# A change to a kernel

A Trainium2 kernel in raw Bass. Each change is traced through the code before it is run; then its result is given, and at the end why.

## The inputs

The reference program's inputs, by name, type and shape:

~~~text
L0_attn_x: float32 [4, 1024, 128]
L0_attn_Wq: float32 [128, 128]
L0_attn_bq: float32 [128]
L0_attn_Wk: float32 [128, 128]
L0_attn_bk: float32 [128]
L0_attn_Wv: float32 [128, 128]
L0_attn_bv: float32 [128]
L0_attn_Wo: float32 [128, 128]
L0_attn_bo: float32 [128]
L0_ffn_centroids: float32 [8, 128]
L0_ffn_ln_g: float32 [8, 128]
L0_ffn_ln_b: float32 [8, 128]
L0_ffn_W1: float32 [8, 128, 512]
L0_ffn_b1: float32 [8, 512]
L0_ffn_W2: float32 [8, 512, 128]
L0_ffn_b2: float32 [8, 128]
L1_attn_Wq: float32 [128, 1024]
L1_attn_Wk: float32 [128, 1024]
L1_attn_Wv: float32 [128, 1024]
L1_attn_Wproj: float32 [1024, 128]
L1_attn_q_rms_w: float32 [64]
L1_attn_k_rms_w: float32 [64]
L1_attn_omega: float32 [16]
L1_attn_u: float32 [16, 64]
L1_ffn_w1_w: float32 [512, 128]
L1_ffn_w1_s: float32 [512]
L1_ffn_w2_w: float32 [512, 128]
L1_ffn_w2_s: float32 [512]
L1_ffn_h1_w: float32 [512, 512]
L1_ffn_h1_s: float32 [512]
L1_ffn_h2_w: float32 [512, 512]
L1_ffn_h2_s: float32 [512]
L1_ffn_w3_w: float32 [128, 512]
L1_ffn_w3_s: float32 [128]
~~~

## The kernel

This version passes the check below. Parts that the changes do not touch are left out, as marked.

~~~python
from contextlib import ExitStack
from itertools import chain
import numpy as np
import concourse.bass as bass
from concourse import mybir
from concourse.alu_op_type import AluOpType as ALU
ACT = mybir.ActivationFunctionType
AX = mybir.AxisListType
F32 = mybir.dt.float32
F32R = mybir.dt.float32r
BF16 = mybir.dt.bfloat16
P = 128
BANK = 512
CHUNK = 512
TILES = CHUNK // P
EPS = 1e-5
POS = 64
MAXROW = 68
MASKED = -1e30
LOWEST = -3e38
class Lane:
    def __init__(self, nc, engine, name, per):
        self.sem, self.engine, self.per, self.base, self.n = nc.alloc_semaphore(name), engine, per, per, 0
# ... lines 24 to 34 left out
def settle(*lanes):
    found, said = [x.n for x in lanes], [x.per for x in lanes]
# ... lines 37 to 39 left out
    for n, _ in enumerate(main):
# ... lines 41 to 45 left out
    for _ in side:
        pass
def barrier(nc):
    nc.all_engine_barrier()
def sbuf(nc, ctx, name, shape, dt=F32):
    return ctx.enter_context(nc.sbuf_tensor(name, shape, dt))
def attention(nc, ps, const, tag, qh, ql, kh, kl, extra, v_of, y_of, groups, heads, seq):
    NB = 4
    W = seq
    IT = seq // P
    HC = seq // BANK
    two = ql is not None and heads == 2
    wide = P // heads
    R = 4 * heads if heads > 2 else 12
    units = [(c, j) for c in range(HC) for j in range((c + 1) * BANK // P)]
    U = len(units) * heads
    assert U % R == 0 and HC == 2 and groups % NB == 0
    RING = 3
    rows = [(t, j0) for t in range(IT) for j0 in range(0, (t + 1) * P, BANK)]
    CH = len(rows) * heads
    assert CH % RING == 0 and U % RING == 0
    n_load = len(qh) + len(kh) + 1 + len(extra) + (len(ql) + len(kl) if two else 0)
    with ExitStack() as ctx:
        QA = [sbuf(nc, ctx, f"{tag}QA{b}", [P, heads, W], F32R) for b in range(NB)]
        KA = [sbuf(nc, ctx, f"{tag}KA{b}", [P, heads, W], F32R) for b in range(NB)]
        QB = [sbuf(nc, ctx, f"{tag}QB{b}", [P, heads, W], F32R) for b in range(NB)] if two else None
        KB = [sbuf(nc, ctx, f"{tag}KB{b}", [P, heads, W], F32R) for b in range(NB)] if two else None
        V = [sbuf(nc, ctx, f"{tag}V{b}", [P, IT, P]) for b in range(NB)]
        prob = sbuf(nc, ctx, f"{tag}prob", [P, R, BANK])
        mx = sbuf(nc, ctx, f"{tag}mx", [P, 2, heads, IT])
        mx2 = sbuf(nc, ctx, f"{tag}mx2", [P, 2, heads, IT // 2])
        negT = sbuf(nc, ctx, f"{tag}negT", [heads * IT, NB, P], F32R)
        spare = sbuf(nc, ctx, f"{tag}spare", [P, RING])
        if two:
            sums = sbuf(nc, ctx, f"{tag}sums", [P, HC, heads, BANK])
        else:
            den = sbuf(nc, ctx, f"{tag}den", [P, BANK])
        rec = sbuf(nc, ctx, f"{tag}rec", [P, TILES * heads])
# ... lines 84 to 88 left out
        O = ps[:, 6, :]
# ... lines 90 to 101 left out
        summed = nc.alloc_semaphore(f"{tag}_summed")
# ... lines 103 to 108 left out
        stored = [nc.alloc_semaphore(f"{tag}_stored{c}") for c in range(HC)]
# ... lines 110 to 121 left out
        def load(g, b, first=True, second=True):
            parts = []
            if first:
                parts += [(QA, r, s) for r, s in qh] + [(KA, r, s) for r, s in kh]
                if two:
                    parts += [(QB, r, s) for r, s in ql] + [(KB, r, s) for r, s in kl]
            if second:
                parts += [(KA if k else QA, r, s) for k, r, s in extra]
            for buf, (r0, r1), src in parts:
                nc.sync.dma_start(buf[b][r0:r1, :, :].bitcast(F32), src(g)).then_inc(ld[b], 16)
            if first:
                nc.sync.dma_start(V[b][:, :, :], v_of(g)).then_inc(ld[b], 16)
        def loaded(engine, r, b):
            engine.wait_ge(ld[b], (r + 1) * 16 * n_load)
        def maxima(g, r, b, h, t, j0):
# ... lines 137 to 143 left out
            j1 = min((t + 1) * P, j0 + BANK)
            s = S1[k % RING]
            diag = j1 == (t + 1) * P
            nc.tensor.matmul(s[:, 0:j1 - j0], QA[b][:, h, t * P:(t + 1) * P], KA[b][:, h, j0:j1], start=True, stop=True).then_inc(s1_full, 1)
            nc.vector.wait_ge(s1_full, n + 1)
            if diag:
                nc.vector.memset(spare[:, k % RING:k % RING + 1], 0.0)
                nc.vector.tensor_tensor_reduce(s[:, 0:j1 - j0], s[:, 0:j1 - j0], const["mask_ij"][:, BANK - (j1 - j0):BANK],
                                               1.0, LOWEST, ALU.add, ALU.max, mx[:, b % 2, h, t:t + 1]).then_inc(s1_free, 1)
            else:
                to = mx2[:, b % 2, h, t - IT // 2:t - IT // 2 + 1]
                nc.vector.tensor_reduce(to, s[:, 0:j1 - j0], axis=AX.X, op=ALU.max).then_inc(s1_free, 1)
        def turn_maxima(g, b, ahead):
            nc.vector.wait_ge(s1_free, (g + 1) * CH + RING)
            upper = mx[:, b % 2, :, IT // 2:IT]
            nc.vector.tensor_tensor(upper, upper, mx2[:, b % 2, :, :], ALU.max).then_inc(mx_done, 1)
            nc.tensor.wait_ge(mx_done, g + 1)
            if ahead:
                nc.tensor.wait_ge(s1_free, (g + 1) * CH + RING + 1)
            nc.tensor.transpose(S1[0][0:heads * IT, 0:P], mx[:, b % 2, :, :].rearrange("p h t -> p (h t)"), const["ident"][:, :]).then_inc(t_full, 1)
            nc.vector.wait_ge(t_full, g + 1)
            nc.vector.tensor_scalar(negT[:, b, :], S1[0][0:heads * IT, 0:P], -1.0, None, ALU.mult).then_inc(neg_full, 1)
            nc.sync.wait_ge(neg_full, g + 2)
            nc.sync.dma_start(QA[b][MAXROW:MAXROW + 1, :, :].bitcast(F32), negT[:, b, :].bitcast(F32)).then_inc(row_full[b], 16)
# ... lines 168 to 170 left out
        def exponentials(g, r, b, u, h):
            c, j = units[u]
            k = u * heads + h
            n = g * U + k
            if k == 0:
                nc.tensor.wait_ge(row_full[b], (r + 1) * 16)
            off = max(0, j * P - c * BANK)
            i0, i1 = c * BANK + off, (c + 1) * BANK
            s = S2[k % RING][:, off:BANK]
            diag = j * P >= c * BANK
            nc.tensor.wait_ge(p_full, n + 1)
            added = diag and not two
            last = nc.tensor.matmul(s, KA[b][:, h, j * P:(j + 1) * P], QA[b][:, h, i0:i1], start=True, stop=not (two or added))
            if two:
                last = nc.tensor.matmul(s, KB[b][:, h, j * P:(j + 1) * P], QB[b][:, h, i0:i1], start=False, stop=True)
            if added:
                last = nc.tensor.matmul(S2[k % RING][:, off:off + P], const["identb"][:, :], const["mask_ji_add"][:, :],
                                        start=False, stop=True)
            last.then_inc(s2_full, 1)
            if diag and not added:
                nc.vector.wait_ge(s2_full, n + 1)
                tile = s[:, 0:P]
                nc.vector.tensor_tensor(tile, tile, const["mask_ji"][:, :], ALU.min).then_inc(s2_masked, 1)
                nc.scalar.wait_ge(s2_masked, masks_before(g, u) + h + 1)
            else:
                nc.scalar.wait_ge(s2_full, n + 1)
            nc.scalar.wait_ge(p_free, n + 1)
            if two:
                nc.scalar.wait_ge(summed, n + 1)
            nc.scalar.activation(prob[:, k % R, off:BANK], s, ACT.Exp).then_inc(p_full, 1)
        def add_up(g, u, h):
            c, j = units[u]
            k = u * heads + h
            off = max(0, j * P - c * BANK)
            pool, total = nc.gpsimd, sums[:, c, h, :]
            if j == 0:
                if h == 0:
                    pool.wait_ge(d_turned, g * HC + c + 1)
                pool.wait_ge(p_full, g * U + k + 1 + RING)
                pool.tensor_tensor(total, prob[:, k % R, :], const["zero"][:, :], ALU.add).then_inc(summed, 1)
                return
            pool.wait_ge(p_full, g * U + k + 1 + RING)
            pool.wait_ge(summed, g * U + k + R - heads + 1)
            pool.tensor_tensor(total[:, off:BANK], total[:, off:BANK], prob[:, k % R, off:BANK], ALU.add).then_inc(summed, 1)
        def values(g, b, u):
            c, j = units[u]
            off = max(0, j * P - c * BANK)
            first, final = j == 0, u + 1 == len(units) or units[u + 1][0] != c
            if first:
                nc.tensor.wait_ge(o_done, g * HC + c + 1)
            nc.tensor.wait_ge(p_full, g * U + (u + 1) * heads + RING)
            for h in range(heads):
                k = u * heads + h
                last = nc.tensor.matmul(O[h * wide:(h + 1) * wide, off:BANK], V[b][:, j, h * wide:(h + 1) * wide],
                                        prob[:, k % R, off:BANK], start=first, stop=final)
            last.then_inc(p_free, heads)
        def copy_den(g, c):
            if two:
                return
            done = sum(1 for x in units if x[0] <= c) * heads
            nc.scalar.wait_ge(p_free, g * U + done + R)
            nc.scalar.activation(den[:, :], O, ACT.Copy).then_inc(d_copied, 1)
        def turn_den(g, c):
            if two:
                nc.tensor.wait_ge(summed, g * U + sum(1 for x in units if x[0] <= c) * heads + R)
# ... lines 236 to 239 left out
                        last = nc.tensor.matmul(D[:, n:n + 1], sums[:, c, h, t * P:(t + 1) * P], const["ones"][:, 0:1], start=True, stop=True)
# ... lines 241 to 243 left out
                    last = nc.tensor.matmul(D[:, t * heads:(t + 1) * heads], den[:, t * P:(t + 1) * P], const["pick"][:, 0:heads],
                                            start=True, stop=True)
            last.then_inc(d_turned, 1)
            nc.vector.wait_ge(d_turned, g * HC + c + 1 + DA)
            nc.vector.reciprocal(rec[:, :], D[:, 0:TILES * heads]).then_inc(r_full, 1)
            nc.vector.wait_ge(r_full, (g * HC + c) * 2 + 1)
            nc.vector.tensor_copy(recw[:, :, :], rec[:, :].unsqueeze(2).to_broadcast([P, TILES * heads, wide])).then_inc(r_full, 1)
        def spread(g, c):
# ... lines 252 to 254 left out
                last = nc.tensor.matmul(D[:, t * P:(t + 1) * P], lhs, const["ident"][:, :], start=True, stop=True)
            last.then_inc(rb_full, 1)
            nc.scalar.wait_ge(rb_full, g * HC + c + 1)
            nc.scalar.activation(recb[:, :], D, ACT.Copy).then_inc(rb_copied, 1)
        def normalise(g, c):
            nc.vector.wait_ge(rb_copied, g * HC + c + 1)
            nc.vector.wait_ge(stored[c], (g + 1) * 16)
            nc.vector.tensor_tensor(oT[:, c, :], O, recb[:, :], ALU.mult).then_inc(o_done, 1)
            nc.sync.wait_ge(o_done, g * HC + c + 2)
            nc.sync.dma_start(y_of(g, c), oT[:, c, :]).then_inc(stored[c], 16)
# ... lines 265 to 321 left out
        def step(g, r, b, r1, r2, more, most):
            b1, b2 = (b + 1) % NB, (b + 2) % NB
            ahead = Maxima(g + 2, r2, b2, most, more)
# ... lines 325 to 327 left out
        def load_when_free(g, b):
            nc.sync.wait_ge(p_free, (g - NB + 1) * U + R)
            load(g, b)
        for b in range(NB):
            n = n_zero = 0
            load(b, b, second=False)
            for buf, pos, engine, copy in ((QA, const["qpos"], nc.vector, nc.vector.tensor_copy), (KA, const["kpos"], nc.gpsimd, nc.scalar.copy)):
                for h in range(heads):
                    copy(buf[b][POS:P, h, :], pos[POS:P, :]).then_inc(setup[b], 1)
                    n += 1
                if not two:
                    engine.memset(buf[b][32:POS, :, :].bitcast(F32), 0.0).then_inc(setup[b], 1)
                    n += 1
                    for h in range(0, heads, 2):
                        nc.scalar.dma_start(buf[b][24:32, h:h + 2, :].bitcast(F32), const["zeros"].partition_broadcast(8)).then_inc(zeroed[b], 16)
                        n_zero += 16
            nc.sync.wait_ge(setup[b], n)
            if n_zero:
                nc.sync.wait_ge(zeroed[b], n_zero)
            load(b, b, first=False)
        nc.vector.sem_inc(neg_full, 1)
        Maxima(0, 0, 0, turn=False).give(1)
        ahead = Maxima(1, 0, 1)
        ahead.give(RING / CH)
        block(0, 0, 0, 0, None, ahead, RING / CH, 1)
        body = groups // NB
        with nc.Fori(0, body - 1) as it:
            nc.disable_value_cache = True
            for b in range(NB):
                g = it * NB + b
                step(g, it, b, it + (b + 1) // NB, it + (b + 2) // NB, True, True)
                load_when_free(g + NB, b)
        for b in range(NB):
            step((body - 1) * NB + b, body - 1, b, body - 1, body - 1, b < 3, b < 2)
        for n in range(lag + 2):
            for action, of_before, x in plan(0, n):
                if of_before:
                    do(action, groups - 1, NB - 1, 1, x)
# ... lines 366 to 371 stand in the diff
        V.did(nc.vector.bn_stats(stats[:, t, :], x[:, t, :]))
    V.need(nc.vector, V.n)
    nc.vector.memset(spare[:, 0:1], 0.0)
    for t in range(TILES):
        V.did(nc.vector.bn_aggr(mv[:, t, :], stats[:, t, :]))
    varied = V.n
    yield
    V.need(nc.scalar, varied)
    root = A.did(nc.scalar.activation(rstd[:, :], mv[:, :, 1], ACT.Sqrt, bias=eps[:, 0:1]))
    yield
    A.need(nc.vector, root)
    V.did(nc.vector.reciprocal(rstd[:, :], rstd[:, :]))
    V.need(nc.vector, V.n)
    for t in range(TILES):
        V.did(nc.vector.tensor_scalar(out[:, t, :], x[:, t, :], mv[:, t, 0:1], rstd[:, t:t + 1],
                                      ALU.subtract, ALU.mult))
    return V.n
def at_once(steps):
    while True:
        try:
            next(steps)
        except StopIteration as end:
            return end.value
def turn(nc, T, A, src, bank, dst, ident):
    for t in range(TILES):
        last = nc.tensor.transpose(bank[:, t * P:(t + 1) * P], src[:, t, :], ident)
# ... lines 398 to 400 left out
def project0(nc, ps, const, ins, scr, tokens, heads):
# ... lines 402 to 404 left out
    with ExitStack() as ctx:
# ... lines 406 to 414 left out
        sem = lambda n: nc.alloc_semaphore(f"p0_{n}")
        w_in, x_in, stored = sem("w_in"), [sem("x_in0"), sem("x_in1")], [sem("stored0"), sem("stored1")]
        turned = sem("turned")
        xT_full = sem("xT_full")
        product = sem("product")
        qk_full = sem("qk_full")
        high_full = sem("high_full")
        v_full = sem("v_full")
        low_full = sem("low_full")
        scaled = sem("scaled")
# ... lines 425 to 428 left out
        def load(c, r, p):
            nc.sync.wait_ge(turned, c + 1)
            nc.sync.dma_start(x[:, p, :, :], ins["x"][bass.ds(c * CHUNK, CHUNK), :].rearrange("(t p) d -> p t d", p=P)).then_inc(x_in[p], 16)
        def transpose(c, r, p):
            nc.tensor.wait_ge(x_in[p], r * 16 + 16)
            nc.tensor.wait_ge(xT_full, c + 1)
            for t in range(TILES):
                last = nc.tensor.transpose(ps[:, p, t * P:(t + 1) * P], x[:, p, t, :], const["ident"][:, :])
            last.then_inc(turned, 1)
            nc.scalar.wait_ge(turned, c + 3)
            nc.scalar.wait_ge(product, c * 6 + 6)
            nc.scalar.activation(xT[:, p, :], ps[:, p, :], ACT.Copy).then_inc(xT_full, 1)
        def project(c, r, p):
# ... lines 442 to 448 left out
            nc.scalar.wait_ge(stored[p], (r + 1) * 16 * STORES)
# ... lines 450 to 453 left out
            for n in range(2):
                nc.scalar.wait_ge(qk_full, c * 2 + n + 3)
                nc.scalar.activation(high[:, p, n, :], full[:, p, n, :], ACT.Copy).then_inc(high_full, 1)
            nc.vector.wait_ge(stored[p], (r + 1) * 16 * STORES)
            for t in range(TILES):
                nc.vector.wait_ge(product, c * 6 + t + 15)
                nc.vector.tensor_tensor(v[:, p, t, :], ps[:, 4 + t, :], bv[:, :], ALU.add).then_inc(v_full, 1)
# ... lines 461 to 463 left out
        def store(c, r, p):
            at = bass.ds(c * CHUNK, CHUNK)
            nc.sync.wait_ge(v_full, c * 4 + 8)
            nc.sync.wait_ge(low_full, c * 2 + 6)
            nc.sync.dma_start(scr["v0"][at, :].rearrange("(t p) n -> p t n", p=P), v[:, p, :, :]).then_inc(stored[p], 16)
            for n, name in enumerate(("q0", "k0")):
                nc.sync.dma_start(scr[name][0, :, at], high[:, p, n, :].bitcast(F32)).then_inc(stored[p], 16)
                nc.sync.dma_start(scr[name][1, :, at], low[:, p, n, :].bitcast(F32)).then_inc(stored[p], 16)
# ... lines 472 to 479 left out
        nc.vector.tensor_scalar(bq[:, :], bq[:, :], scale, None, ALU.mult).then_inc(scaled, 1)
# ... lines 481 to 493 left out
        for p in range(2):
            nc.sync.wait_ge(stored[p], 16 * STORES * (chunks // 2 + 1))
        barrier(nc)
def middle(nc, ps, const, ins, scr, tokens, experts, hidden, heads, dim):
# ... lines 498 to 500 left out
    HD = heads * dim
    PAIRS = HD // P
    with ExitStack() as ctx:
# ... lines 504 to 515 left out
        G = sbuf(nc, ctx, "mG", [P, heads])
        om, om1, slopes = (sbuf(nc, ctx, f"m{n}", [P, heads]) for n in ("om", "om1", "slopes"))
        iota = sbuf(nc, ctx, "miota", [P, TILES, experts])
        eps, spare = sbuf(nc, ctx, "meps", [P, 1]), sbuf(nc, ctx, "mspare", [P, 1])
# ... lines 520 to 538 left out
        sem = lambda n: nc.alloc_semaphore(f"m_{n}")
        w_first, w_expert, w_rest, c_in, j_in = sem("w_first"), sem("w_expert"), sem("w_rest"), sem("c_in"), sem("j_in")
        out_x, out_g, out_v, out_qk = sem("out_x"), sem("out_g"), sem("out_v"), sem("out_qk")
        s0, s1 = sem("setup_v"), sem("setup_a")
# ... lines 543 to 558 left out
        def prepare():
# ... lines 560 to 575 left out
            nc.sync.dma_start(scr["ku"], usq[:, :]).then_inc(w_rest, 16)
            nc.sync.wait_ge(w_rest, n_rest + 16)
            nc.sync.dma_start(sq[:, 0:HD], scr["ku"].rearrange("h d -> (h d)").partition_broadcast(P)).then_inc(w_rest, 16)
# ... lines 579 to 586 left out
            nc.scalar.activation(om1[:, :], om1[:, :], ACT.Exp, scale=-1.0).then_inc(s1, 1)
# ... lines 588 to 594 left out
        ident = const["ident"][:, :]
# ... lines 596 to 602 left out
        def load(c, T, V, A):
            at = bass.ds(c * CHUNK, CHUNK)
            for lane in (T, V, A):
                lane.need(nc.sync, lane.n)
            nc.sync.dma_start(y[:, :, :], scr["y0"][:, at].rearrange("(k p) n -> p k n", p=P)).then_inc(c_in, 16)
            nc.sync.dma_start(x[:, :, :], ins["x"][at, :].rearrange("(t p) d -> p t d", p=P)).then_inc(c_in, 16)
# ... lines 609 to 724 left out
        def after(c, T, V, A):
            at = bass.ds(c * CHUNK, CHUNK)
# ... lines 727 to 737 left out
            def multiply(k):
                t, kind = items[k]
# ... lines 740 to 742 left out
                bank = 3 + k % 2 * 2
# ... lines 744 to 759 left out
            def reduce(k):
                t, kind = items[k]
# ... lines 762 to 768 left out
            def scale(k):
                t, kind = items[k]
# ... lines 771 to 784 left out
            def transpose(k, half):
                t, kind = items[k]
                if kind == 2:
                    return
                V.need(nc.tensor, out_at[k][1])
                if evac:
                    V.need(nc.tensor, evac[-1])
                else:
                    A.need(nc.tensor, zc)
                for m in range(4):
                    b = half * 4 + m
                    last = nc.tensor.transpose(ps[:, 7, m * P:(m + 1) * P], qk[:, kind, b * P:(b + 1) * P], ident)
                turned[k] = T.did(last)
                if kind == 0 and half == 0:
                    nc.vector.wait_ge(out_qk, c * 64 * TILES + (t + 1) * 64)
                    nc.scalar.wait_ge(out_qk, c * 64 * TILES + (t + 1) * 64)
                T.need(nc.scalar, turned[k])
                wn = (wqn, wkn)[kind]
                view = ps[:, 7, :].rearrange("p (m i) -> p m i", i=P)
                to = slice(half * 4, half * 4 + 4)
                hi = A.did(nc.scalar.activation(high[:, kind, to, :], view, ACT.Copy, scale=wn[:, 0:1]))
                A.need(nc.vector, hi)
                evac.append(V.did(nc.vector.scalar_tensor_tensor(low[:, kind, to, :], view, wn[:, 0:1],
                                                                 high[:, kind, to, :].bitcast(F32), ALU.mult, ALU.subtract)))
                if kind == 1 and half == 1:
                    V.need(nc.sync, evac[-1])
                    for n, name in enumerate(("q1", "k1")):
                        for part, buf in enumerate((high, low)):
                            nc.sync.dma_start(scr[name][part, :, at][:, t * P:(t + 1) * P].rearrange("(k p) i -> p k i", p=P),
                                              buf[:, n, :, :].bitcast(F32)).then_inc(out_qk, 16)
# ... lines 815 to 833 left out
        def gates(c, T, V, A):
            at = bass.ds(c * CHUNK, CHUNK)
# ... lines 836 to 897 left out
        T, V, A = lanes("l", PER["T"], PER["V"], PER["A"])
# ... lines 899 to 910 left out
        for part in (ending, after, gates):
# ... lines 912 to 917 left out
def final(nc, ps, const, ins, scr, result, tokens, hidden, kc):
    PER = {"T": 19, "V": 36, "A": 15}
    FC = hidden // P
    with ExitStack() as ctx:
# ... lines 922 to 926 left out
        eps, spare = sbuf(nc, ctx, "feps", [P, 1]), sbuf(nc, ctx, "fspare", [P, 1])
# ... lines 928 to 932 left out
        wp_in, w_in, c_in, out, s0 = (nc.alloc_semaphore(f"f_{n}") for n in ("wp_in", "w_in", "c_in", "out", "s0"))
        weights = [(w1[:, :], ins["fw1"]), (w2[:, :], ins["fw2"]), (sc[:, :, :], ins["fsc"]), (h1[:, :, :], ins["fh1"]),
                   (h2[:, :, :], ins["fh2"]), (w3[:, :, :], ins["fw3"]), (s3[:, :], ins["fs3"].partition_broadcast(P))]
        nc.sync.dma_start(wp[:, :, :], ins["wproj"]).then_inc(wp_in, 16)
# ... lines 937 to 940 left out
        ident = const["ident"][:, :]
# ... lines 942 to 944 left out
        def load(c, T, V, A):
            at = bass.ds(c * CHUNK, CHUNK)
            for lane in (T, V, A):
                lane.need(nc.sync, lane.n)
            nc.sync.dma_start(y[:, :, :], scr["y1"][:, at].rearrange("(k p) n -> p k n", p=P)).then_inc(c_in, 16)
            nc.sync.dma_start(x[:, :, :], scr["x2"][at, :].rearrange("(t p) d -> p t d", p=P)).then_inc(c_in, 16)
        def before(c, T, V, A):
            V.need(nc.tensor, V.n)
            A.need(nc.tensor, A.n)
            nc.tensor.wait_ge(c_in, c * 32 + 32)
            nc.vector.wait_ge(c_in, c * 32 + 32)
# ... lines 956 to 970 left out
        def network(T, V, A):
            ring = []
            def bank():
# ... lines 974 to 1014 left out
        def after(c, T, V, A):
# ... lines 1016 to 1032 left out
            nc.sync.dma_start(result[bass.ds(c * CHUNK, CHUNK), :].rearrange("(t p) d -> p t d", p=P), res[:, :, :]).then_inc(out, 16)
# ... lines 1034 to 1048 left out
        for _ in before(0, *first):
# ... lines 1050 to 1054 left out
        barrier(nc)
        T, V, A = lanes("l", PER["T"], PER["V"], PER["A"])
# ... lines 1057 to 1065 left out
        barrier(nc)
        final_lanes = lanes("e", 0, 0, 0)
        step(steps - 1, *final_lanes, True, False)
        for _ in after(steps - 1, *final_lanes):
            pass
        nc.sync.wait_ge(out, 16 * (steps + 1))
def build(nc, ins, result, B, S, upto=5):
    tokens = B * S
    H0, H1, DIM1 = 16, 16, 64
    D0 = P // H0
    ps = nc.alloc_psum_tensor("ps", [P, 8, BANK], F32)
    def scratch(name, shape):
        return nc.dram_tensor(name, shape, F32, kind="Internal").ap()
    scr = {"q0": scratch("s_q0", [2, P, tokens]), "k0": scratch("s_k0", [2, P, tokens]), "v0": scratch("s_v0", [tokens, 512]),
# ... lines 1080 to 1083 left out
    with ExitStack() as ctx:
        const = {n: sbuf(nc, ctx, f"c_{n}", s, d) for n, s, d in (
            ("ident", [P, P], F32), ("identb", [P, P], BF16), ("mask_ji_add", [P, P], BF16), ("mask_ij", [P, BANK], BF16), ("mask_ji", [P, P], F32),
            ("ones", [P, 1], F32), ("zero", [P, BANK], F32), ("pick", [P, 4], F32))}
        c_in, c_set = nc.alloc_semaphore("c_in"), nc.alloc_semaphore("c_set")
        with ExitStack() as tmp:
            mask, mask_add, zero = sbuf(nc, tmp, "c_mask", [P, P]), sbuf(nc, tmp, "c_mask_add", [P, P]), sbuf(nc, tmp, "c_zero0", [1, 4 * S])
            for d, s in ((const["ident"], ins["ident"]), (mask, ins["mask_ij"]), (mask_add, ins["mask_ji_add"]), (const["mask_ji"], ins["mask_ji"]), (const["pick"], ins["pick"])):
                nc.sync.dma_start(d[:, :], s).then_inc(c_in, 16)
            nc.vector.memset(const["mask_ij"][:, :], 0.0).then_inc(c_set, 1)
            nc.vector.memset(const["zero"][:, :], 0.0).then_inc(c_set, 1)
            nc.vector.memset(const["ones"][:, :], 1.0).then_inc(c_set, 1)
            nc.vector.memset(zero[:, :], 0.0).then_inc(c_set, 1)
            nc.vector.wait_ge(c_in, 80)
            nc.vector.tensor_copy(const["identb"][:, :], const["ident"][:, :]).then_inc(c_set, 1)
            nc.vector.tensor_copy(const["mask_ji_add"][:, :], mask_add[:, :]).then_inc(c_set, 1)
            nc.vector.wait_ge(c_set, 1)
            nc.vector.tensor_copy(const["mask_ij"][:, BANK - P:BANK], mask[:, :]).then_inc(c_set, 1)
            nc.sync.wait_ge(c_set, 7)
            nc.sync.dma_start(scr["zero"].rearrange("(a n) -> a n", a=1), zero[:, :]).then_inc(c_in, 16)
            nc.sync.wait_ge(c_in, 96)
            barrier(nc)
# ... lines 1106 to 1108 left out
        def batch(g, per):
            return g // per, g % per
        def head_rows(src, part, per, heads, dim):
            def of(g):
                b, m = batch(g, per)
                return src[part, bass.ds(m * (heads * dim), heads * dim), bass.ds(b * S, S)].rearrange("(h d) i -> d h i", d=dim)
            return of
        def values_of(src, per):
            def of(g):
                b, m = batch(g, per)
                return src[bass.ds(b * S, S), bass.ds(m * P, P)].rearrange("(t p) n -> p t n", p=P)
            return of
        def out_of(dst, per):
            def of(g, c):
                b, m = batch(g, per)
                return dst[bass.ds(m * P, P), bass.ds(b * S + c * BANK, BANK)]
            return of
        def zeros_for(heads):
            return lambda g: scr["zero"].rearrange("(a h n) -> a h n", a=1, n=S)[:, 0:heads, :]
        if upto >= 2:
            with ExitStack() as pos:
                p_in = nc.alloc_semaphore("a0_p_in")
                const["qpos"], const["kpos"] = sbuf(nc, pos, "c_qpos", [P, S]), sbuf(nc, pos, "c_kpos", [P, S])
                nc.sync.dma_start(const["qpos"][POS:P, :], ins["qpos"]).then_inc(p_in, 16)
                nc.sync.dma_start(const["kpos"][POS:P, :], ins["kpos0"]).then_inc(p_in, 16)
                nc.vector.wait_ge(p_in, 32)
                nc.scalar.wait_ge(p_in, 32)
                per = H0 // 4
                rows = [head_rows(scr["q0"], part, per, 4, D0) for part in range(2)]
                krows = [head_rows(scr["k0"], part, per, 4, D0) for part in range(2)]
                attention(nc, ps, const, "a0",
                          [((0, 8), rows[0]), ((8, 16), rows[0]), ((16, 24), rows[1])], None,
                          [((0, 8), krows[0]), ((8, 16), krows[1]), ((16, 24), krows[0])], None,
                          [(False, (MAXROW, MAXROW + 1), zeros_for(4))], values_of(scr["v0"], per), out_of(scr["y0"], per), B * per, 4, S)
# ... lines 1143 to 1165 stand in the diff
    f = np.float32
    x = a["L0_attn_x"]
    B, S, _ = x.shape
    E, _, F = a["L0_ffn_W1"].shape
    C = np.ascontiguousarray
    o = {"x": x.reshape(B * S, P)}
    o["wq0"], o["wk0"] = C(a["L0_attn_Wq"].T), C(a["L0_attn_Wk"].T)
    o["bq0"], o["bk0"] = a["L0_attn_bq"].reshape(P, 1), a["L0_attn_bk"].reshape(P, 1)
    wv = np.zeros((P, 16, 32), f)
    wv[:, :, 0:8] = a["L0_attn_Wv"].T.reshape(P, 16, 8)
    bv = np.zeros((16, 32), f)
    bv[:, 0:8] = a["L0_attn_bv"].reshape(16, 8)
    bv[:, 8] = 1.0
    o["wv0"], o["bv0"] = wv.reshape(P, 512), bv.reshape(512)
    wo = np.zeros((16, 32, P), f)
    wo[:, 0:8] = a["L0_attn_Wo"].T.reshape(16, 8, P)
    o["wo0"] = C(wo.reshape(4, P, P).transpose(1, 0, 2))
    o["bo0"] = a["L0_attn_bo"]
    o["cent"] = C(a["L0_ffn_centroids"].T)
    o["ln_g"], o["ln_b"] = C(a["L0_ffn_ln_g"].T), C(a["L0_ffn_ln_b"].T)
    o["w1"] = C(a["L0_ffn_W1"].transpose(1, 0, 2))
    o["b1"] = C(a["L0_ffn_b1"].reshape(E, F // P, P).transpose(2, 0, 1))
    o["w2"] = C(a["L0_ffn_W2"].reshape(E, F // P, P, P).transpose(2, 0, 1, 3))
    o["b2"] = a["L0_ffn_b2"]
    o["wq1"], o["wk1"], o["wv1"] = a["L1_attn_Wq"], a["L1_attn_Wk"], a["L1_attn_Wv"]
    o["wproj"] = C(a["L1_attn_Wproj"].reshape(8, P, P).transpose(1, 0, 2))
    o["qn"] = np.concatenate([a["L1_attn_q_rms_w"]] * 2).reshape(P, 1)
    o["kn"] = np.concatenate([a["L1_attn_k_rms_w"]] * 2).reshape(P, 1)
    o["kn_row"], o["u"], o["omega"] = a["L1_attn_k_rms_w"], a["L1_attn_u"], a["L1_attn_omega"]
    o["fw1"], o["fw2"] = C(a["L1_ffn_w1_w"].T), C(a["L1_ffn_w2_w"].T)
    o["fh1"] = C(a["L1_ffn_h1_w"].T.reshape(4, P, 512).transpose(1, 0, 2))
    o["fh2"] = C(a["L1_ffn_h2_w"].T.reshape(4, P, 512).transpose(1, 0, 2))
    o["fw3"] = C(a["L1_ffn_w3_w"].T.reshape(4, P, P).transpose(1, 0, 2))
    o["fs3"] = a["L1_ffn_w3_s"]
    o["fsc"] = C(np.stack([a[f"L1_ffn_{n}_s"].reshape(4, P) for n in ("w1", "w2", "h1", "h2")]).transpose(2, 0, 1))
    o["ident"] = np.eye(P, dtype=f)
    upper = np.triu(np.ones((P, P), f), 1)
    o["mask_ij"] = upper * f(MASKED)
    o["mask_ji_add"] = upper.T * f(MASKED)
    o["mask_ji"] = np.where(upper.T > 0, f(MASKED), -f(LOWEST))
    pos = np.arange(S, dtype=f) - f(S // 2)
    q = np.zeros((P - POS, S), f)
    q[0] = q[1] = -pos
    q[2] = q[3] = 1.0
    k0 = np.zeros((P - POS, S), f)
    k0[0], k0[2], k0[MAXROW - POS] = 1.0, pos, 1.0
    k1 = np.zeros((P - POS, S), f)
    k1[MAXROW - POS] = 1.0
    o["qpos"], o["kpos0"], o["kpos1"] = q, k0, k1
# ... lines 1215 to 1220 stand in the diff
    return o, B, S
def kernel(**inputs):
    import concourse.bacc as bacc
    from concourse.bass_utils import run_bass_kernel_spmd
    arrays, B, S = layout({k: np.asarray(v) for k, v in inputs.items()})
    nc = bacc.Bacc("TRN2", target_bir_lowering=False, num_devices=1)
    given, ins = {}, {}
    for name, a in arrays.items():
        given[f"in_{name}"] = np.ascontiguousarray(a)
        ins[name] = nc.dram_tensor(f"in_{name}", a.shape, mybir.dt.from_np(a.dtype), kind="ExternalInput").ap()
    result = nc.dram_tensor("out_0", (B * S, P), F32, kind="ExternalOutput").ap()
    build(nc, ins, result, B, S)
    r = run_bass_kernel_spmd(nc, [given], core_ids=[0])
    return r.results[0]["out_0"].reshape(B, S, P)
~~~

## The check

Each version is built for the chip and then run in the instruction-level simulator with its race detector on. The run must end, and the outputs must be finite and agree with the reference within bounds. A version can fail by a data race, a semaphore race, a deadlock, NaN or inf, wrong values, a read of memory that it has not written, or a refusal by the build. The simulator fills memory that was never written with NaN and refuses most reads of bytes that still belong to an earlier tile.

## Change 1, to the kernel above

~~~diff
--- before.py
+++ after.py
@@ -366,6 +366,298 @@
         for c in range(HC):
             nc.sync.wait_ge(stored[c], 16 * (groups + 1))
         barrier(nc)
+def attend_pairs(nc, ps, const, ins, scr, B, S, heads, dim):
+    NB, NP, RING, CH = 4, 4, 2, S // BANK
+    PAIRS = heads // 2
+    G, IT = B * PAIRS, S // P
+    EXT, ROW = 2 * dim // 2, 68
+    units = [(c, j) for c in range(CH) for j in range((c + 1) * TILES)]
+    NU = len(units)
+    LAST = {c: max(u for u, (cu, _) in enumerate(units) if cu == c) for c in range(CH)}
+    rows = [(h, t, j0) for h in range(2) for t in range(IT) for j0 in range(0, (t + 1) * P, BANK)]
+    HALF, NM = NU // 2, len(rows)
+    share = [2, 3, 3, 2, 0, 2] + [2] * 6
+    assert G % NB == 0 and sum(share[:HALF]) == NM // 2 == sum(share[HALF:])
+    def jobs(g, u):
+        found = []
+        if u == 4 and 0 < g <= G:
+            found.append(("den", g - 1, 0))
+        if u == HALF and g + 1 < G:
+            found.append(("turn", g + 1, 0))
+        if u in (2, 3) and g > 1:
+            found.append(("spread", g - 2, u - 2))
+        x = g + 1 if u < HALF else g + 2
+        if x < G and g < G:
+            done = sum(share[:u]) if u < HALF else sum(share[HALF:u])
+            found += [("max", x, (NM // 2 if u < HALF else 0) + done + k) for k in range(share[u])]
+        return found
+    ahead = [("max", 0, k) for k in range(NM)] + [("turn", 0, 0)] + [("max", 1, k) for k in range(NM // 2)]
+    slots = [(g, u) for g in range(G + 2) for u in range(NU) if g < G or u < NU]
+    order = ahead + [job for g, u in slots for job in jobs(g, u)]
+    at = {job: d for d, job in enumerate(order)}
+    freed = [0]
+    for kind, _, _ in order:
+        freed.append(freed[-1] + (kind != "den"))
+    def unit(g, u):
+        return g * NU + u
+    def added(g, u):
+        return g * (NU - CH) + sum(1 for c, j in units[:u] if j)
+    with ExitStack() as ctx:
+        QA, KA, QB, KB = ([sbuf(nc, ctx, f"a1{n}{b}", [P, 2, S], F32R) for b in range(NB)] for n in ("QA", "KA", "QB", "KB"))
+        V = [sbuf(nc, ctx, f"a1V{b}", [P, IT, P]) for b in range(NB)]
+        prob = [sbuf(nc, ctx, f"a1prob{r}", [P, 2, BANK]) for r in range(NP)]
+        total = [[sbuf(nc, ctx, f"a1sum{r}{c}", [P, 2, BANK]) for c in range(CH)] for r in range(2)]
+        raw = [[sbuf(nc, ctx, f"a1raw{r}{c}", [P, BANK]) for c in range(CH)] for r in range(2)]
+        out = [sbuf(nc, ctx, f"a1out{c}", [P, BANK]) for c in range(CH)]
+        den, rec = sbuf(nc, ctx, "a1den", [P, BANK]), sbuf(nc, ctx, "a1rec", [P, BANK])
+        hi, parts = sbuf(nc, ctx, "a1hi", [P, BANK], F32R), sbuf(nc, ctx, "a1parts", [P, BANK], F32R)
+        ones = sbuf(nc, ctx, "a1ones", [P, 32])
+        pick = sbuf(nc, ctx, "a1pick", [P, CH, P], F32R)
+        odd = sbuf(nc, ctx, "a1odd", [P, 1])
+        mx, mx2 = sbuf(nc, ctx, "a1mx", [P, 2, 2, IT]), sbuf(nc, ctx, "a1mx2", [P, 2, 2, IT // 2])
+        neg = sbuf(nc, ctx, "a1neg", [2 * IT, 2, P], F32R)
+        spare = sbuf(nc, ctx, "a1spare", [P, RING])
+        SD = [ps[:, r, :] for r in range(RING)]
+        SE = [ps[:, 2 + 2 * r:4 + 2 * r, :] for r in range(2)]
+        O = [ps[:, 6 + c, :] for c in range(CH)]
+        sem = lambda n: nc.alloc_semaphore(f"a1_{n}")
+        loaded = [sem(f"loaded{b}") for b in range(NB)]
+        row_in = [sem(f"row_in{b}") for b in range(NB)]
+        stored = [sem(f"stored{c}") for c in range(CH)]
+        job_full, job_free = sem("job_full"), sem("job_free")
+        scored, weighed, valued, summed = sem("scored"), sem("weighed"), sem("valued"), sem("summed")
+        o_kept, den_kept, rec_full, hi_full, parts_full = sem("o_kept"), sem("den_kept"), sem("rec_full"), sem("hi_full"), sem("parts_full")
+        max_full, c_in, c_set = sem("max_full"), sem("c_in"), sem("c_set")
+        def load(x):
+            b, (n, m) = x % NB, divmod(x, PAIRS)
+            tok, dims = slice(n * S, n * S + S), slice(m * P, m * P + P)
+            heads_of = lambda name, part: scr[name][part, dims, tok].rearrange("(h d) i -> d h i", d=dim)
+            if x >= NB:
+                nc.sync.wait_ge(valued, unit(x - NB, NU - 1) + 1)
+            for buf, r0, src in ((KA, 0, heads_of("k1", 0)), (QA, 0, heads_of("q1", 0)),
+                                 (KA, EXT, scr["g1"].rearrange("(a h) n -> a h n", a=4)[:, m * 2:m * 2 + 2, tok]),
+                                 (KB, 0, heads_of("k1", 1)), (KB, dim, heads_of("k1", 0)),
+                                 (QB, 0, heads_of("q1", 0)), (QB, dim, heads_of("q1", 1))):
+                n_rows = src.shape[0]
+                nc.sync.dma_start(buf[b][r0:r0 + n_rows, :, :].bitcast(F32), src).then_inc(loaded[b], 16)
+            nc.sync.dma_start(V[b][:, :, :], scr["v1"][tok, dims].rearrange("(t p) n -> p t n", p=P)).then_inc(loaded[b], 16)
+        N_LOAD = 8
+        def store(x, c):
+            n, m = divmod(x, PAIRS)
+            nc.sync.wait_ge(job_free, freed[at["spread", x, c] + 1])
+            nc.sync.dma_start(scr["y1"][m * P:m * P + P, n * S + c * BANK:n * S + c * BANK + BANK], out[c][:, :]).then_inc(stored[c], 16)
+        def sync_program():
+            for x in range(NB):
+                load(x)
+            for g, u in slots:
+                if u == 2 and 1 <= g and g - 1 + NB < G:
+                    load(g - 1 + NB)
+                if u in (2, 3) and g > 1:
+                    store(g - 2, u - 2)
+            for c in range(CH):
+                nc.sync.wait_ge(stored[c], 16 * G)
+        def tensor_program():
+            pe = nc.tensor
+            def job(d):
+                kind, x, k = order[d]
+                b, bank = x % NB, SD[d % RING]
+                if d >= RING:
+                    if order[d - RING][0] == "den":
+                        pe.wait_ge(den_kept, order[d - RING][1] + 1)
+                    else:
+                        pe.wait_ge(job_free, freed[d - RING + 1])
+                if kind == "max":
+                    h, t, j0 = rows[k]
+                    j1 = min((t + 1) * P, j0 + BANK)
+                    if k == 0:
+                        pe.wait_ge(loaded[b], (x // NB + 1) * 16 * N_LOAD)
+                        if x == 0:
+                            pe.wait_ge(c_set, SETS)
+                    last = pe.matmul(bank[:, 0:j1 - j0], QA[b][0:ROW, h, t * P:(t + 1) * P], KA[b][0:ROW, h, j0:j1], start=True, stop=True)
+                elif kind == "turn":
+                    pe.wait_ge(max_full, x + 1)
+                    last = pe.transpose(bank[0:2 * IT, 0:P], mx[:, x % 2, :, :].rearrange("p h t -> p (h t)"), const["ident"][:, :])
+                elif kind == "den":
+                    pe.wait_ge(summed, added(x + 1, 0))
+                    for c in range(CH):
+                        for h in range(2):
+                            r = 32 * (2 * c + h)
+                            last = pe.matmul(bank[r:r + 32, :], ones[:, :], total[x % 2][c][:, h, :], start=True, stop=True)
+                else:
+                    pe.wait_ge(parts_full, x + 1)
+                    last = pe.matmul(bank[:, :], pick[:, k, :], parts[:, :], start=True, stop=True)
+                last.then_inc(job_full, 1)
+            def scores(g, u):
+                (c, j), n, b = units[u], unit(g, u), g % NB
+                off = max(0, j * P - c * BANK)
+                if u == 0:
+                    pe.wait_ge(row_in[b], (g // NB + 1) * 16)
+                if n >= 2:
+                    pe.wait_ge(weighed, n - 1)
+                diag = j * P >= c * BANK
+                for h in range(2):
+                    s = SE[n % 2][:, h, off:BANK]
+                    keys, queries = slice(j * P, (j + 1) * P), slice(c * BANK + off, (c + 1) * BANK)
+                    pe.matmul(s, KA[b][0:ROW + 1, h, keys], QA[b][0:ROW + 1, h, queries], start=True, stop=False)
+                    last = pe.matmul(s, KB[b][:, h, keys], QB[b][:, h, queries], start=False, stop=not diag)
+                    if diag:
+                        last = pe.matmul(SE[n % 2][:, h, off:off + P], const["identb"][:, :], const["mask_ji_add"][:, :], start=False, stop=True)
+                last.then_inc(scored, 1)
+            def values(g, u):
+                (c, j), n, b = units[u], unit(g, u), g % NB
+                off = max(0, j * P - c * BANK)
+                if j == 0 and g > 0:
+                    pe.wait_ge(o_kept, (g - 1) * CH + c + 1)
+                pe.wait_ge(weighed, n + 1)
+                p = weights_of(g, u)
+                for h in range(2):
+                    last = pe.matmul(O[c][h * dim:(h + 1) * dim, off:BANK], V[b][:, j, h * dim:(h + 1) * dim], p[:, h, off:BANK],
+                                     start=j == 0, stop=u == LAST[c])
+                last.then_inc(valued, 1)
+            for d in range(len(ahead)):
+                job(d)
+            d = len(ahead)
+            for g, u in slots:
+                if g < G:
+                    scores(g, u)
+                for _ in jobs(g, u):
+                    job(d)
+                    d += 1
+                n = unit(g, u) - 2
+                if 0 <= n < G * NU:
+                    values(*divmod(n, NU))
+        def weights_of(g, u):
+            c, j = units[u]
+            return total[g % 2][c] if j == 0 else prob[added(g, u) % NP]
+        def vector_program():
+            dve = nc.vector
+            def job(d):
+                kind, x, k = order[d]
+                bank = SD[d % RING]
+                if kind == "den":
+                    return
+                dve.wait_ge(job_full, d + 1)
+                if kind == "max":
+                    h, t, j0 = rows[k]
+                    w = min((t + 1) * P, j0 + BANK) - j0
+                    if j0 + w == (t + 1) * P:
+                        dve.memset(spare[:, d % RING:d % RING + 1], 0.0)
+                        dve.tensor_tensor_reduce(bank[:, 0:w], bank[:, 0:w], const["mask_ij"][:, BANK - w:BANK], 1.0, LOWEST, ALU.add, ALU.max,
+                                                 mx[:, x % 2, h, t:t + 1]).then_inc(job_free, 1)
+                    else:
+                        dve.tensor_reduce(mx2[:, x % 2, h, t - IT // 2:t - IT // 2 + 1], bank[:, 0:w], axis=AX.X, op=ALU.max).then_inc(job_free, 1)
+                    if k == NM - 1:
+                        dve.wait_ge(job_free, freed[d + 1])
+                        upper = mx[:, x % 2, :, IT // 2:IT]
+                        dve.tensor_tensor(upper, upper, mx2[:, x % 2, :, :], ALU.max).then_inc(max_full, 1)
+                elif kind == "turn":
+                    dve.tensor_scalar(neg[:, x % 2, :], bank[0:2 * IT, 0:P], -1.0, None, ALU.mult).then_inc(job_free, 1)
+                else:
+                    dve.wait_ge(o_kept, x * CH + k + 1)
+                    if x:
+                        dve.wait_ge(stored[k], 16 * x)
+                    dve.tensor_tensor(out[k][:, :], bank[:, :], raw[x % 2][k][:, :], ALU.mult).then_inc(job_free, 1)
+            dve.memset(ones[:, :], 1.0).then_inc(c_set, 1)
+            dve.wait_ge(c_in, 16 * 4)
+            for b in range(NB):
+                for h in range(2):
+                    dve.tensor_copy(QA[b][EXT:ROW + 1, h, :], qpos[EXT:ROW + 1, :]).then_inc(c_set, 1)
+            dve.tensor_copy(pick[:, :, :], picks[:, :, :]).then_inc(c_set, 1)
+            for d in range(len(ahead)):
+                job(d)
+            d = len(ahead)
+            for g, u in slots:
+                for _ in jobs(g, u):
+                    job(d)
+                    d += 1
+                if u in (5, 7, 9, 11) and 0 < g <= G:
+                    part = slice((u - 5) // 2 * P, (u - 5) // 2 * P + P)
+                    dve.wait_ge(den_kept, g)
+                    if g > 1:
+                        dve.wait_ge(parts_full, g - 1)
+                    dve.reciprocal(rec[:, part], den[:, part]).then_inc(rec_full, 1)
+                if u == 1 and g > 1:
+                    dve.wait_ge(hi_full, g - 1)
+                    if g > 2:
+                        dve.wait_ge(job_full, at["spread", g - 3, CH - 1] + 1)
+                    dve.scalar_tensor_tensor(parts[:, :], hi[:, :].bitcast(F32), odd[:, 0:1], rec[:, :], ALU.mult, ALU.add).then_inc(parts_full, 1)
+        def scalar_program():
+            act = nc.scalar
+            act.wait_ge(c_in, 16 * 4)
+            for b in range(NB):
+                for h in range(2):
+                    act.copy(KA[b][EXT:ROW + 1, h, :], kpos[EXT:ROW + 1, :]).then_inc(c_set, 1)
+            def exponentials(g, u):
+                (c, j), n = units[u], unit(g, u)
+                off = max(0, j * P - c * BANK)
+                act.wait_ge(scored, n + 1)
+                if j == 0:
+                    if g > 1:
+                        act.wait_ge(job_full, at["den", g - 2, 0] + 1)
+                elif added(g, u) >= NP:
+                    act.wait_ge(summed, added(g, u) - NP + 1)
+                    act.wait_ge(valued, ring_unit[added(g, u) - NP] + 1)
+                act.activation(weights_of(g, u)[:, :, off:BANK], SE[n % 2][:, :, off:BANK], ACT.Exp).then_inc(weighed, 1)
+            def row(x):
+                act.wait_ge(job_free, freed[at["turn", x, 0] + 1])
+                act.dma_start(QA[x % NB][ROW:ROW + 1, :, :].bitcast(F32), neg[:, x % 2, :].bitcast(F32)).then_inc(row_in[x % NB], 16)
+            def keep(x, c):
+                act.wait_ge(valued, unit(x, LAST[c]) + 1)
+                if x > 1:
+                    act.wait_ge(job_free, freed[at["spread", x - 2, c] + 1])
+                act.activation(raw[x % 2][c][:, :], O[c], ACT.Copy).then_inc(o_kept, 1)
+            row(0)
+            for g, u in slots:
+                if g < G:
+                    exponentials(g, u)
+                if u == 2 and 0 < g <= G:
+                    keep(g - 1, 1)
+                if u == HALF and g < G:
+                    keep(g, 0)
+                if u == 5 and 0 < g <= G:
+                    act.wait_ge(job_full, at["den", g - 1, 0] + 1)
+                    if g > 1:
+                        act.wait_ge(rec_full, 4 * (g - 1))
+                    act.activation(den[:, :], SD[at["den", g - 1, 0] % RING], ACT.Copy).then_inc(den_kept, 1)
+                if u == 8 and g + 1 < G:
+                    row(g + 1)
+                if u == 0 and g > 1:
+                    act.wait_ge(rec_full, 4 * (g - 1))
+                    if g > 2:
+                        act.wait_ge(parts_full, g - 2)
+                    act.activation(hi[:, :], rec[:, :], ACT.Copy).then_inc(hi_full, 1)
+        def gpsimd_program():
+            pool = nc.gpsimd
+            for g in range(G):
+                for u, (c, j) in enumerate(units):
+                    if j == 0:
+                        continue
+                    off = max(0, j * P - c * BANK)
+                    pool.wait_ge(weighed, unit(g, u) + 1)
+                    if j == 1:
+                        pool.wait_ge(valued, unit(g, u - 1) + 1)
+                    elif added(g, u):
+                        pool.wait_ge(summed, added(g, u))
+                    t = total[g % 2][c][:, :, off:BANK]
+                    pool.tensor_tensor(t, t, weights_of(g, u)[:, :, off:BANK], ALU.add).then_inc(summed, 1)
+        ring_unit = [unit(g, u) for g in range(G) for u, (_, j) in enumerate(units) if j]
+        SETS = 1 + 2 * NB + 1 + 2 * NB
+        with ExitStack() as tmp:
+            qpos, kpos = prob_view(prob, 0), prob_view(prob, 1)
+            picks = total[0][0][:, 0, 0:CH * P].rearrange("p (c m) -> p c m", c=CH)
+            nc.sync.dma_start(qpos[EXT:P, :], ins["qpos"]).then_inc(c_in, 16)
+            nc.sync.dma_start(kpos[EXT:P, :], ins["kpos1"]).then_inc(c_in, 16)
+            nc.sync.dma_start(picks, ins["pick1"]).then_inc(c_in, 16)
+            nc.sync.dma_start(odd[:, :], ins["odd"]).then_inc(c_in, 16)
+            nc.sync.wait_ge(c_set, SETS)
+            sync_program()
+            tensor_program()
+            scalar_program()
+            vector_program()
+            gpsimd_program()
+            barrier(nc)
+def prob_view(prob, r):
+    return prob[r][:, :, :].rearrange("p h n -> p (h n)")
 def layernorm(nc, V, A, x, out, stats, mv, rstd, eps, spare, after):
     V.need(nc.vector, after)
     for t in range(TILES):
@@ -1143,23 +1435,7 @@
         if upto >= 3:
             middle(nc, ps, const, ins, scr, tokens, 8, 512, H1, DIM1)
         if upto >= 4:
-            with ExitStack() as pos:
-                p_in = nc.alloc_semaphore("a1_p_in")
-                const["qpos"], const["kpos"] = sbuf(nc, pos, "c_qpos1", [P, S]), sbuf(nc, pos, "c_kpos1", [P, S])
-                nc.sync.dma_start(const["qpos"][POS:P, :], ins["qpos"]).then_inc(p_in, 16)
-                nc.sync.dma_start(const["kpos"][POS:P, :], ins["kpos1"]).then_inc(p_in, 16)
-                nc.vector.wait_ge(p_in, 32)
-                nc.scalar.wait_ge(p_in, 32)
-                per = H1 // 2
-                q = [head_rows(scr["q1"], part, per, 2, DIM1) for part in range(2)]
-                k = [head_rows(scr["k1"], part, per, 2, DIM1) for part in range(2)]
-                def slopes_of(g):
-                    b, m = batch(g, per)
-                    return scr["g1"].rearrange("(a h) n -> a h n", a=4)[:, bass.ds(m * 2, 2), bass.ds(b * S, S)]
-                attention(nc, ps, const, "a1", [((0, 64), q[0])], [((0, 64), q[0]), ((64, 128), q[1])],
-                          [((0, 64), k[0])], [((0, 64), k[1]), ((64, 128), k[0])],
-                          [(True, (POS, POS + 4), slopes_of), (False, (MAXROW, MAXROW + 1), zeros_for(2))],
-                          values_of(scr["v1"], per), out_of(scr["y1"], per), B * per, 2, S)
+            attend_pairs(nc, ps, const, ins, scr, B, S, H1, DIM1)
         if upto >= 5:
             final(nc, ps, const, ins, scr, result, tokens, 512, H1 * DIM1 // P)
 def layout(a):
@@ -1215,6 +1491,11 @@
     o["jpos"] = C(np.tile(pos, B).reshape(B * S // CHUNK, TILES, P).transpose(0, 2, 1))
     o["slopes"] = np.array([2.0 ** (-(n + 1) / 2) for n in range(16)], f)
     o["iota"] = np.tile(np.arange(E, dtype=f) - E, (TILES, 1))
+    o["pick1"] = np.zeros((P, 2, P), f)
+    for c in range(2):
+        for h in range(2):
+            o["pick1"][32 * (2 * c + h):32 * (2 * c + h) + 2, c, 64 * h:64 * h + 64] = 1.0
+    o["odd"] = -(np.arange(P) % 2).astype(f).reshape(P, 1)
     o["pick"] = np.zeros((P, 4), f)
     for n in range(4):
         o["pick"][32 * n + 8, n] = 1.0
~~~

### Trace

**Step 1. Inventory.**
- Hunk 1 adds `attend_pairs` and `prob_view`. New SBUF: QA/KA/QB/KB ×4, V ×4, prob ×4, total, raw, out, den, rec, hi, parts, ones, pick, odd, mx, mx2, neg, spare. PSUM: SD banks 0–1, SE banks 2–5, O banks 6–7. There are 24 semaphores named `a1_*`.
- Hunk 2 replaces the "a1" `attention` call, dropping its qpos/kpos buffers, their `p_in` waits and the zero row load.
- Hunk 3 adds inputs `pick1` [128,2,128] and `odd` [128,1].

**Step 2. Space.** S = 1024. QA..KB take 16×8192 = 131072 bytes; V 16384; prob 16384; total 16384; raw 8192; out 4096; den and rec 4096; hi and parts 4096: 200704 in all. Small ones: ones 128, pick 1024, odd 4, mx 128, mx2 64, neg 1024, spare 8 = 2380. Constants: 512+256+256+1024+512+4+2048+16 = 4628. The sum is 207712; the Trainium skill's SBUF page gives about 208 KiB usable, leaving about 5,100 for padding. It fits.

**Step 3. Schedule counts.** Units: 4 for c=0 and 8 for c=1, NU=12. Rows: 12 per head, NM=24. Shares 2+3+3+2+0+2=12 and 6×2=12, so the assert holds. `ahead` covers max 0, turn 0 and the first half of max 1; slots (0,0..5) give the second half of 1, (0,6) turn 1, then the first half of 2. The tail: den G-1 at (G,4), spread G-1 at (G+1,2..3). Every job occurs once.

**Step 4. Setup.** Are staged bytes overwritten early? `qpos`, `kpos` and `picks` lie in prob[0], prob[1] and total[0][0]. Four DMAs give `c_in` 64, awaited by both copiers. `c_set`: DVE 1+8+1, ACT 8 = 18 = SETS. PE waits SETS at its first job, and the first exponential waits `scored`, so overwriting follows the copies. `KA` rows 64–68 are copied by ACT and then rows 64–67 overwritten by the g1 load; `nc.sync.wait_ge(c_set, SETS)` precedes all loads. Waits stand at full totals, so mixed increments are harmless.

**Step 5. Operands unwritten?** Max reads rows 0:68: 64 loaded, QA 64–67 from qpos, KA 64–67 from g1. Scores read 0:69, where QA row 68 is the neg DMA and KA row 68 is kpos1's 1.0. KB and QB are loaded on all 128 rows, with k_lo·q_hi and k_hi·q_lo as in the removed call. The old zero rows are no longer read.

**Step 6. Loads.** `load(g-1+NB)` at (g,2) waits `valued` for (g-1,11), which PE issues at slot (g,1). For x=4 this is `valued >= 12`. PE completes in order, so earlier scores from that buffer are finished. `loaded` is 8×16 per round, awaited in full before max k=0. Closed.

**Step 7. SD ring.** Job d waits on job d-2: `freed[d-RING+1]`, or `den_kept`. At slot (g,5) the first max follows a max at d-2, and the second follows den, so it waits `den_kept >= g`. ACT supplies that at its slot 5 after exp(g,5), whose scores precede these jobs on PE. exp(g,5) is ring number 10g+3, needing ring 10g-1, unit (g-1,11): valued at PE slot (g,1) and summed by Pool. No cycle. DVE returns at once for den, and `freed` excludes den.

**Step 8. Maxima and rows.** Combining waits `job_free` through its own job, so same-engine RAW is fenced. PE turn x waits `max_full` x+1. mx[x%2] is rewritten for x+2 only after a `job_full` later than the turn. neg[x%2] is rewritten by turn x+2, which comes after PE's scores(x,0) waited `row_in`. The DMA [16,128] to [1,2,1024] keeps order h·1024+t·128+i. Could the row DMA overwrite QA row 68 while group x-4 reads it? It follows turn x on PE, later than those scores.

**Step 9. Scores and exponentials.** SE pair n%2 is rewritten after `weighed >= n-1`, meaning exp n-2 ended. start=True per bank clears one group only; then the KB and mask matmuls accumulate. identb.T @ mask_ji_add puts -1e30 where j>i. The two-bank ACT read is permitted: the advanced-details page states that trn2 reads several banks in one instruction. The output slot: j=0 goes to total[g%2], after den(g-2)'s `job_full`; otherwise prob, after both readers four ring steps back: `summed` and `valued`.

**Step 10. Pool sums.** Does Pool add into total while PE reads it? For j==1, `pool.wait_ge(valued, unit(g, u - 1) + 1)` holds it until values(j=0) ended. Later adds wait `summed >= added(g,u)`. For j=2 of c=0 in g=0, added=1: the first add. All in SBUF, legal for Pool.

**Step 11. O and raw.** values(g,0) waits `o_kept >= 2(g-1)+1`; values(g,4) waits 2(g-1)+2. ACT's order keep(0,0), keep(0,1), keep(1,0) matches. keep(g,0) reads bank 6 after valued(g,3); PE is then on bank 7. raw[x%2][c] waits spread x-2. At (g,6) ACT's keep needs values(g,3), issued at PE slot 5. No collision or cycle.

**Step 12. Denominator.** den x waits `summed >= 10(x+1)`, all adds. Four 32-row outputs at partitions 0, 32, 64, 96 fill the bank, so den has no unwritten row. ACT copies after `rec_full >= 4(g-1)`. Reciprocals in four parts wait `parts_full` g-1, so rec is consumed. hi at (g,0) waits 4(g-1); parts waits `hi_full` g-1, which also fences DVE's RAW on rec, and the last spread of g-3 through `job_full`. Values: even rows become rounded rec, odd rows rec minus hi; pick1 sums rows r and r+1 with r = 32(2c+h) into columns 64h..64h+63. Correct reciprocals.

**Step 13. Output.** `out[k]` waits `stored[k] >= 16x`, one DMA in flight each. The address m·128, n·1024+c·512 equals the old `out_of`. At the end sync waits 16·G, then the barrier.

**Step 14. Operand legality.** At most one PSUM tensor input per DVE instruction; SBUF pairs start at partition 0; f32r operands are produced as F32R. Matmuls with 68 or 69 contraction rows start at partition 0; the Trainium skill does not give a rule against that count. The end of `middle` is left out; its closing order is not visible.

**Step 15. Weighing.** No fault was found. The riskiest new access is Pool's in-place add into the total that PE reads as weights, closed by the `valued` wait at j==1; next is the den bank, closed by `den_kept`. Residual risk lies in space padding and builder rules on the odd contraction sizes. The forecast is a pass.

Verdict before the run: it passes the check (chance of passing: 80 in 100).

### Result

The version passed the check. It also gave the right result on a Trainium2 chip.

## Why change 1 passed

A near version deadlocked:

~~~text
DeadlockException: Deadlock detected!
simulate(): machine quiescent with 21 timeline(s) still parked — deadlock:
  The program has branches, so an instruction said to be still to come may never run.
  Core 0: PE is stuck at I-26031 (Matmult, kernel.py:485): a1_summed (Sem185) is 320 and must be >= 330. Everything found on this core that adds to it has run; PL I-31821 (TensorTensor, kernel.py:642) is the last in program order.
[cut]
~~~

From that version to this one:

~~~diff
--- before.py
+++ after.py
@@ -381,5 +381,5 @@
     def jobs(g, u):
         found = []
-        if u == 4 and g > 0:
+        if u == 4 and 0 < g <= G:
             found.append(("den", g - 1, 0))
         if u == HALF and g + 1 < G:
~~~

The easiest place to break is the drain of the schedule. `slots` runs over `range(G + 2)`, and its filter `if g < G or u < NU` removes nothing, since every `u` is below `NU`. So slot (G+1, 4) exists, and `jobs` must refuse it a denominator itself.

In this version `if u == 4 and 0 < g <= G:` does so. The last denominator is group G-1, placed at (G, 4), and its wait `pe.wait_ge(summed, added(x + 1, 0))` asks for 10·G. Each group supplies NU - CH = 12 - 2 = 10 increments from Pool, so that value is reached.

The near version had only `g > 0`. At (G+1, 4) it queued `("den", G, 0)`, for a group that does not exist, with the wait 10·(G+1). The message shows exactly this: `a1_summed` stands at 320 and must reach 330, and everything that adds to it has run. Hence G = 32, and no increment was left to come. PE stopped there and the engines could not meet at the closing barrier.

The rule comes from the code and the message: a wait must not exceed the total of the increments the program issues. The consumers were already bounded: ACT's denominator copy and DVE's reciprocals both test `0 < g <= G`.

The trace in hindsight. Step 3 decided the tail: it places the last denominator at (G,4) and says every job occurs once, which is right for this version. It neither quotes the guard `0 < g <= G` nor asks what happens at (G+1,4), a slot that `u < NU` does not remove, so it passes over the one place where the near version hung. Step 12 has the right wait, 10(x+1), but does not set it against the total of 10·G. Recounted and found correct: 207712 bytes, 18 for `SETS`, 24 semaphores, ring number 10g+3. The result settles the doubts of steps 14 and 15 for this build: the space fits and contraction over 68 and 69 rows is accepted. Step 14 also left the unseen end of `middle` open; the run showed no fault there.

To carry over. When a software-pipelined schedule runs extra drain rounds, list the jobs that each extra round generates and compare the highest wait of those jobs with the total number of increments the producers issue; check that a filter such as `u < NU` really excludes something.
